# A change to a kernel

A Trainium2 kernel in raw Bass. Each change is traced through the code before it is run; then its result is given, and at the end why.

## The inputs

From the reference program:

~~~python
kernel_name = 'mk_conv_seq_d4_conv_nchw96_r2_73770f'
~~~

The reference program's inputs, by name, type and shape:

~~~text
x: float32 [8, 48, 64, 64]
L0_conv_r_m: float32 []
L0_conv_wh_m: float32 [48, 5]
L0_conv_ww_m: float32 [48, 5]
L0_conv_r_l: float32 []
L0_conv_wh_l: float32 [48, 5]
L0_conv_ww_l: float32 [48, 5]
L0_conv_w_fuse: float32 [48, 48]
L0_conv_bnf_g: float32 [48]
L0_conv_bnf_b: float32 [48]
L0_conv_bnf_m: float32 [48]
L0_conv_bnf_v: float32 [48]
L0_conv_dg_wh: float32 [48, 3]
L0_conv_dg_ww: float32 [48, 3]
L0_conv_dg_g: float32 [48]
L0_conv_dg_b: float32 [48]
L0_conv_dg_m: float32 [48]
L0_conv_dg_v: float32 [48]
L0_conv_act_a: float32 [48]
L0_conv_ca_w1: float32 [8, 48]
L0_conv_ca_g: float32 [8]
L0_conv_ca_b: float32 [8]
L0_conv_ca_m: float32 [8]
L0_conv_ca_v: float32 [8]
L0_conv_ca_a: float32 [8]
L0_conv_ca_wh: float32 [48, 8]
L0_conv_ca_ww: float32 [48, 8]
L1_conv_w_f: float32 [192, 96, 3, 3]
L1_conv_b_f: float32 [192]
L1_conv_w_b: float32 [192, 96, 3, 3]
L1_conv_b_b: float32 [192]
L1_conv_w_proj: float32 [48, 96]
L1_conv_gamma: float32 [48]
L1_conv_beta: float32 [48]
L2_conv_w_f: float32 [192, 96, 3, 3]
L2_conv_b_f: float32 [192]
L2_conv_w_b: float32 [192, 96, 3, 3]
L2_conv_b_b: float32 [192]
L2_conv_w_proj: float32 [48, 96]
L2_conv_gamma: float32 [48]
L2_conv_beta: float32 [48]
L3_conv_w1: float32 [288, 48]
L3_conv_g1: float32 [288]
L3_conv_b1: float32 [288]
L3_conv_m1: float32 [288]
L3_conv_v1: float32 [288]
L3_conv_wd: float32 [288, 1, 3, 3]
L3_conv_gd: float32 [288]
L3_conv_bd: float32 [288]
L3_conv_md: float32 [288]
L3_conv_vd: float32 [288]
L3_conv_w2: float32 [48, 288]
L3_conv_g2: float32 [48]
L3_conv_b2: float32 [48]
L3_conv_m2: float32 [48]
L3_conv_v2: float32 [48]
~~~

## The kernel

This version passes the check below. Parts that the changes do not touch are left out, as marked.

~~~python
import concourse.bass as bass
from concourse import mybir
from contextlib import ExitStack
import numpy as np
F32 = mybir.dt.float32
F32R = mybir.dt.float32r
I32 = mybir.dt.int32
ALU = mybir.AluOpType
ACT = mybir.ActivationFunctionType
AX = mybir.AxisListType
B, C, H, W = 8, 48, 64, 64
P = 128
HALF = 64
HB = B // 2
PAIRS = C // 2
BW = B * W
WP = W + 2
ROW = B * WP
HID = 6 * C
SETS_H = 3
REST = HID - 2 * P
QUARTERS = P // REST
QB = B // QUARTERS
W1_COLS = (2 + QUARTERS) * P
EPS = 1e-5
BANKS = 8
K_AX, K_DG = 5, 3
TAPS = 2 * K_AX + 1 + K_DG
OFFSETS = [*range(-2, 3), *range(-2, 3), 0, -1, 0, 1]
SPAN = 2 * H - 1
SETS = PAIRS + C
COLS = 2 * SETS
PER_BANK = 3
def wait(eng, sem, value):
    if isinstance(value, int) and value <= 0:
        return
    eng.wait_ge(sem, value)
def release(nc, sems):
    nc.clear_and_free_semaphores(sems)
    nc.all_engine_barrier()
def held(eng, value):
    return value if isinstance(value, int) else eng.snap(value)
def peeled(eng, count, body):
    body(0)
    with eng.Fori(1, count) as k:
        body(k)
def axial_filters(nc, D, ctx_hs):
    ctx = ExitStack()
    with ctx:
        sems = []
        ctx.callback(release, nc, sems)
        def sb(name, shape, dt=F32):
            return ctx.enter_context(nc.sbuf_tensor(name, shape, dt))
        def sem(name):
# ... lines 55 to 67 stand in the diff
        xr = sb("xr", [P, 2, BW])
        xc = sb("xc", [P, 2, 2, HB, H])
        stage = sb("stage", [P, 4, BW])
        ps = [ctx.enter_context(nc.psum_tensor(f"axps{i}", [P, BW], F32)) for i in range(BANKS)]
        loaded = sem("a_loaded")
        iota_done = sem("a_iota")
        hat_steps = sem("a_hat_steps")
        hat_ready = sem("a_hat_ready")
        built = sem("a_built")
        kept_a = sem("a_kept_act")
        kept_d = sem("a_kept_dve")
        x_in = [sem(f"a_x_in{s}") for s in range(2)]
        pair_copied = sem("a_pair_copied")
        filtered = sem("a_filtered")
        staged_a = sem("a_staged_act")
        staged_d = sem("a_staged_dve")
        stored = [sem(f"a_stored{s}") for s in range(4)]
        zeroed = sem("a_zeroed")
        groups = [list(range(i, min(i + PER_BANK, H))) for i in range(0, H, PER_BANK)]
        NG = len(groups)
        n_act, n_dve = (NG + 1) // 2, NG // 2
# ... lines 89 to 95 stand in the diff
                    sp.dma_start(xc[:, s], D["x_cols"][pair].rearrange("p (a b y) -> p a b y", a=2, b=HB)
                                 ).then_inc(x_in[s], 16)
                def step(k, last=False):
                    for s in range(2):
                        pair = held(sp, 2 * k + s)
                        ahead = held(sp, 2 * k + s + 2)
                        done = held(sp, 2 * k + s + 1)
                        sp.wait_ge(staged_a, done)
                        sp.wait_ge(staged_d, done)
                        sp.dma_start(D["mixed"][pair], stage[:, 2 * s, :]).then_inc(stored[2 * s], 16)
                        sp.dma_start(D["edged"][pair], stage[:, 2 * s + 1, :]).then_inc(stored[2 * s + 1], 16)
                        if not last:
                            load(ahead, s)
                for s in range(2):
                    load(s, s)
                with sp.Fori(0, PAIRS // 2 - 1) as k:
                    step(k)
                step(PAIRS // 2 - 1, last=True)
                for s in range(4):
                    sp.wait_ge(stored[s], 16 * (PAIRS // 2))
# ... lines 116 to 121 stand in the diff
                for n in range(0, NG, 2):
                    act.wait_ge(built, n + 1)
                    g = groups[n]
                    nc.scalar.activation(filt[:, :, g[0]:g[0] + len(g)],
                                         ps[n % BANKS][:, 0:COLS * len(g)].rearrange("p (i c) -> p c i", c=COLS),
                                         ACT.Copy).then_inc(kept_a, 1)
                def step(k):
                    for s in range(2):
                        act.wait_ge(filtered, 4 * k + 2 * s + 1)
                        wait(act, stored[2 * s], 16 * k)
                        nc.scalar.activation(stage[:, 2 * s, :], ps[2 * s][:, :], ACT.Copy).then_inc(staged_a, 1)
                peeled(act, PAIRS // 2, step)
            @block.vector
            def _(dve):
                nc.vector.memset(fy[:, :, :, :], 0.0).then_inc(hat_steps, 1)
                nc.vector.memset(fx[:, :, :, :, :], 0.0).then_inc(hat_steps, 1)
                dve.wait_ge(loaded, 32)
                dve.wait_ge(iota_done, 1)
                nc.vector.tensor_copy(dist[:, 0, :], disti[:, :]).then_inc(hat_steps, 1)
                nc.vector.tensor_scalar(radius[:, :], tapc[:, 1:2], 1.0, None, ALU.max).then_inc(hat_steps, 1)
                dve.wait_ge(hat_steps, 4)
                nc.vector.tensor_tensor(shift[:, :], radius[:, :], tapc[:, 0:1], ALU.mult).then_inc(hat_steps, 1)
                dve.wait_ge(hat_steps, 5)
                nc.vector.tensor_scalar(dist[:, 1, :], dist[:, 0, :], shift[:, 0:1], None, ALU.subtract).then_inc(hat_steps, 1)
                dve.wait_ge(hat_steps, 6)
                nc.vector.tensor_scalar(dist[:, 0, :], dist[:, 1, :], -1.0, 1.0, ALU.mult, ALU.add).then_inc(hat_steps, 1)
                nc.vector.tensor_scalar(dist[:, 2, :], dist[:, 1, :], 1.0, None, ALU.add).then_inc(hat_steps, 1)
                dve.wait_ge(hat_steps, 8)
                nc.vector.tensor_tensor(dist[:, 1, :], dist[:, 0, :], dist[:, 2, :], ALU.min).then_inc(hat_steps, 1)
                dve.wait_ge(hat_steps, 9)
                nc.vector.tensor_scalar(hat[:, :], dist[:, 1, :], 0.0, None, ALU.max).then_inc(hat_ready, 1)
                for n in range(1, NG, 2):
                    dve.wait_ge(built, n + 1)
                    g = groups[n]
                    nc.vector.tensor_copy(filt[:, :, g[0]:g[0] + len(g)],
                                          ps[n % BANKS][:, 0:COLS * len(g)].rearrange("p (i c) -> p c i", c=COLS)
                                          ).then_inc(kept_d, 1)
                dve.wait_ge(kept_a, n_act)
                dve.wait_ge(kept_d, n_dve)
                def copy_pair(pair, s):
                    for q in range(2):
                        for h in range(2):
                            lo = h * HALF
                            nc.vector.tensor_copy(fy[lo:lo + HALF, s, q, lo:lo + HALF].unsqueeze(1),
                                                  filt[lo:lo + HALF, bass.ds(pair + q * SETS, 1), :])
# ... lines 167 to 181 stand in the diff
                pe.wait_ge(hat_ready, 1)
                for n, g in enumerate(groups):
                    if n >= BANKS:
                        m = n - BANKS
# ... lines 186 to 193 stand in the diff
                pe.wait_ge(kept_d, n_dve)
                def step(k):
                    for s in range(2):
                        wait(pe, x_in[s], 32 * k + 32)
                        wait(pe, pair_copied, 2 * k + s + 1)
                        for q in range(2):
                            bank = ps[2 * s + q]
                            wait(pe, staged_d if q else staged_a, 2 * k + s - 1)
                            nc.tensor.matmul(bank[:, :], fy[:, s, q, :], xr[:, s, :],
                                             start=True, stop=False, skip_group_check=True)
                            for b in range(HB):
                                for h in range(2):
                                    mm = nc.tensor.matmul(bank[h * HALF:(h + 1) * HALF, b * P:(b + 1) * P],
                                                          xc[:, s, h, b, :], fx[:, s, q, h, :],
                                                          start=False, stop=True, skip_group_check=True)
                            mm.then_inc(filtered, 1)
                peeled(pe, PAIRS // 2, step)
def mix_channels(nc, D, hs):
    ctx = ExitStack()
    UNIT = 4
    UC = UNIT * HB * W
    with ctx:
        sems = []
        ctx.callback(release, nc, sems)
        def sb(name, shape, dt=F32):
            return ctx.enter_context(nc.sbuf_tensor(name, shape, dt))
        def sem(name):
            sems.append(nc.alloc_semaphore(name))
            return sems[-1]
        kept = hs[:, 0:H // 2, :].rearrange("p a n -> p (a n)").rearrange("p (u n) -> p u n", n=UC)
        mixed = sb("mixed_sb", [P, 2, UC])
        edged = sb("edged_sb", [P, 2, UC])
        scaled = sb("scaled", [P, 2, UC])
        total = sb("total", [P, 2, UC])
        minus = sb("minus", [P, 2, UC])
        wf = sb("wf", [P, P])
        par = sb("par", [P, 9])
        half_power = sb("half_power", [P, 2])
        var = sb("var", [P, 2])
        rs = sb("rs", [P, 2])
        scale = sb("scale", [P, 2])
        shift = sb("shift_bn", [P, 4])
        slope = sb("slope", [P, 1])
        ps = [ctx.enter_context(nc.psum_tensor(f"mxps{i}", [P, BW], F32)) for i in range(4)]
        loaded = sem("m_loaded")
        steps = sem("m_steps")
        consts = sem("m_consts")
        x_in = [sem(f"m_x_in{s}") for s in range(2)]
        zeroed = sem("m_zeroed")
        multiplied = sem("m_multiplied")
        affine = sem("m_affine")
        added = sem("m_added")
        negs = sem("m_negs")
        done = sem("m_done")
        with nc.Block() as block:
            @block.sync
            def _(sp):
                sp.dma_start(wf[:, :], D["w_fuse_T"]).then_inc(loaded, 16)
                sp.dma_start(par[:, :], D["mix_params"]).then_inc(loaded, 16)
                sp.wait_ge(zeroed, 2)
                def load(u, s):
                    for q, tile in (("mixed", mixed), ("edged", edged)):
                        src = D[q].rearrange("k (a y) (h n) -> k a y h n", a=2, h=2)
                        src = D[q + "_c"]
                        for h in range(2):
                            sp.dma_start(tile[h * HALF:h * HALF + C, s, :].rearrange("p (y n) -> p y n", y=UNIT),
                                         src[:, u, :, h, :]).then_inc(x_in[s], 16)
                def step(k):
                    for s in range(2):
                        u = held(sp, 2 * k + s)
                        used = held(sp, 2 * k + s - 1)
                        wait(sp, done, used)
                        load(u, s)
                peeled(sp, H // UNIT // 2, step)
            @block.gpsimd
            def _(pool):
# ... lines 270 to 272 left out
                pool.wait_ge(loaded, 32)
# ... lines 274 to 279 left out
                pool.tensor_tensor(shift[:, 0:2], par[:, 2:7:4], scale[:, :], ALU.mult).then_inc(steps, 1)
                pool.wait_ge(steps, 5)
                pool.tensor_tensor(shift[:, 2:4], par[:, 1:6:4], shift[:, 0:2], ALU.subtract).then_inc(steps, 1)
                pool.wait_ge(steps, 6)
                pool.tensor_tensor(shift[:, 0:1], shift[:, 2:3], shift[:, 3:4], ALU.add).then_inc(consts, 1)
                pool.tensor_scalar(slope[:, :], par[:, 8:9], -1.0, 0.0, ALU.add, ALU.add).then_inc(consts, 1)
            @block.tensor
            def _(pe):
                pe.wait_ge(loaded, 32)
                def step(k):
                    for s in range(2):
                        wait(pe, x_in[s], 64 * k + 64)
                        wait(pe, affine, 4 * k + 2 * s - 2)
                        for j in range(2):
                            nc.tensor.matmul(ps[2 * s + j][:, :], wf[0:HALF + C, :],
                                             mixed[0:HALF + C, s, j * BW:(j + 1) * BW],
                                             start=True, stop=True).then_inc(multiplied, 1)
                peeled(pe, H // UNIT // 2, step)
            @block.scalar
            def _(act):
                act.wait_ge(consts, 2)
                def step(k):
                    for s in range(2):
                        wait(act, done, 2 * k + s - 1)
                        for j in range(2):
                            act.wait_ge(multiplied, 4 * k + 2 * s + j + 1)
                            nc.scalar.activation(scaled[:, s, j * BW:(j + 1) * BW], ps[2 * s + j][:, :], ACT.Identity,
                                                 bias=shift[:, 0:1], scale=scale[:, 0:1]).then_inc(affine, 1)
                peeled(act, H // UNIT // 2, step)
            @block.vector
            def _(dve):
                dve.wait_ge(consts, 2)
                dve.wait_ge(zeroed, 2)
                def step(k):
                    for s in range(2):
                        dve.wait_ge(affine, 4 * k + 2 * s + 2)
                        dve.wait_ge(x_in[s], 64 * k + 64)
                        nc.vector.scalar_tensor_tensor(total[:, s, :], edged[:, s, :], scale[:, 1:2], scaled[:, s, :],
                                                       ALU.mult, ALU.add).then_inc(added, 1)
                        dve.wait_ge(added, 2 * k + s + 1)
                        nc.vector.tensor_scalar(minus[:, s, :], total[:, s, :], 0.0, slope[:, 0:1], ALU.min, ALU.mult
                                                ).then_inc(negs, 1)
                        dve.wait_ge(negs, 2 * k + s + 1)
                        nc.vector.tensor_tensor(kept[:, bass.ds(2 * k + s, 1), :].rearrange("p a n -> p (a n)"),
                                                minus[:, s, :], total[:, s, :], ALU.add).then_inc(done, 1)
                peeled(dve, H // UNIT // 2, step)
def coordinate_attention(nc, D, hs, out_rows):
    ctx = ExitStack()
    UNIT = 4
    with ctx:
        sems = []
        ctx.callback(release, nc, sems)
        def sb(name, shape, dt=F32):
            return ctx.enter_context(nc.sbuf_tensor(name, shape, dt))
# ... lines 334 to 349 left out
        loaded = sem("c_loaded")
        steps = sem("c_steps")
        consts = sem("c_consts")
# ... lines 353 to 362 left out
        with nc.Block() as block:
            @block.sync
            def _(sp):
                sp.dma_start(w1[:, :], D["ca_w1_T"]).then_inc(loaded, 16)
                sp.dma_start(wg[:, :, :], D["ca_wg_T"]).then_inc(loaded, 16)
                sp.dma_start(par[:, :], D["ca_params"]).then_inc(loaded, 16)
                def step(k):
                    for s in range(2):
                        u = held(sp, 2 * k + s)
                        ready = held(sp, 2 * k + s + 1)
                        sp.wait_ge(times_h, ready)
                        for h in range(2):
                            sp.dma_start(out_rows[u, :, :, h, :], xg[h * HALF:h * HALF + C, s]).then_inc(stored[s], 16)
                peeled(sp, H // UNIT // 2, step)
# ... lines 377 to 379 left out
            def _(pool):
                pool.memset(power[:, :], -0.5).then_inc(steps, 1)
                pool.wait_ge(loaded, 48)
# ... lines 383 to 389 left out
                pool.tensor_scalar(cs[:, 0:1], tmp[:, 2:3], 1.0 / W, 0.0, ALU.mult, ALU.add).then_inc(consts, 1)
                pool.wait_ge(steps, 5)
                pool.tensor_tensor(cs[:, 1:2], par[:, 1:2], tmp[:, 3:4], ALU.subtract).then_inc(consts, 1)
                pool.tensor_scalar(cs[:, 2:3], par[:, 4:5], -1.0, 0.0, ALU.add, ALU.add).then_inc(consts, 1)
            @block.tensor
            def _(pe):
                pe.wait_ge(loaded, 48)
                pe.wait_ge(summed, 2)
                for h in range(2):
                    lo = h * HALF
                    mm = nc.tensor.matmul(ps[0][lo:lo + HALF, :], w1[lo:lo + C, :],
                                          means[lo:lo + C, :, :].rearrange("p a n -> p (a n)"), start=True, stop=True)
                mm.then_inc(squeezed, 1)
                pe.wait_ge(zdone, 1)
                for a in range(2):
                    for h in range(2):
                        lo = h * HALF
                        mm = nc.tensor.matmul(ps[1][lo:lo + HALF, a * H * HB:(a + 1) * H * HB],
                                              wg[lo:lo + HALF, a, :], z[lo:lo + HALF, 2, a * H * HB:(a + 1) * H * HB],
# ... lines 409 to 411 left out
            def _(act):
                act.wait_ge(consts, 3)
# ... lines 414 to 418 left out
            def _(dve):
# ... lines 420 to 430 left out
                def step(k):
                    for s in range(2):
                        u = dve.snap(2 * k + s) if not isinstance(k, int) else 2 * k + s
                        nc.vector.tensor_tensor(xa[:, s], flat[:, bass.ds(u, 1)].rearrange("p a y n -> p (a y) n"),
                                                a_w.unsqueeze(1).broadcast_to([P, UNIT, HB * W]), ALU.mult).then_inc(times_w, 1)
                        dve.wait_ge(times_w, 2 * k + s + 1)
                        wait(dve, stored[s], 32 * k)
                        nc.vector.tensor_tensor(xg[:, s].rearrange("p y (b w) -> p (y b) w", b=HB),
                                                xa[:, s].rearrange("p y (b w) -> p (y b) w", b=HB),
                                                a_h[:, bass.ds(u, 1), :].rearrange("p a n -> p (a n)").unsqueeze(2).broadcast_to([P, UNIT * HB, W]),
                                                ALU.mult).then_inc(times_h, 1)
                peeled(dve, H // UNIT // 2, step)
def lstm_scans(nc, D, hs, rows_in, weights, tag):
# ... lines 444 to 446 left out
    parts = [slice(j * HB * W, (j + 1) * HB * W) for j in range(2)]
    with ctx:
        sems = []
        ctx.callback(release, nc, sems)
        def sb(name, shape, dt=F32):
            return ctx.enter_context(nc.sbuf_tensor(name + tag, shape, dt))
# ... lines 453 to 484 left out
        with nc.Block() as block:
            @block.sync
            def _(sp):
                sp.dma_start(w[:, :], D[weights]).then_inc(w_loaded, 16)
# ... lines 489 to 493 left out
                with sp.Fori(0, H // 2 - 1) as k:
# ... lines 495 to 503 left out
            def _(pool):
# ... lines 505 to 509 left out
                def step(k, last=False):
                    for s in range(2):
                        for d in range(2):
                            if d:
                                state_lo(2 * k + s, 2 * k + s, 0, s)
                            elif s:
                                state_lo(2 * k, k * -2 + (H - 1), 1, 0)
                            elif not (isinstance(k, int) and k == 0):
                                state_lo(2 * k - 1, k * -2 + H, 1, 1)
                            if not last:
                                split_lo(2 * k + s + 2, d, s)
# ... lines 521 to 537 left out
                with pool.Fori(1, H // 2 - 1) as k:
                    step(k)
                step(H // 2 - 1, last=True)
            @block.tensor
            def _(pe):
                pe.wait_ge(w_split, 2)
                with pe.Fori(0, H // 2) as k:
                    for s in range(2):
                        for d in range(2):
                            pe.wait_ge(x_lo[d], 2 * k + s + 1)
                            pe.wait_ge(h_hi[d], 2 * k + s + 1)
                            def taps(m, weight, part, first, last):
                                for t in range(3):
                                    mm = nc.tensor.matmul(ps[d][m][0:K, :], weight[:, d, m, t, :],
                                                          xh[0:K, d, s, part, :, t:t + W],
                                                          start=(first and t == 0), stop=(last and t == 2))
                                return mm
                            for m in range(2):
                                taps(m, w_hi, 0, True, False)
                                taps(m, w_lo, 0, False, False)
                            pe.wait_ge(h_lo[d], 2 * k + s + 1)
                            for m in range(2):
                                taps(m, w_hi, 1, False, True).then_inc(gates[d][m], 1)
            @block.scalar
            def _(act):
# ... lines 563 to 571 left out
                def step(k, last=False):
                    for s in range(2):
                        for d in range(2):
                            n, f = near[d], far[d]
                            act.wait_ge(gates[d][0], 2 * k + s + 1)
                            nc.scalar.activation(gate_if[0:K, d, :], ps[d][0][0:K, :], ACT.Sigmoid).then_inc(sig_if[d], 1)
                            act.wait_ge(gates[d][1], 2 * k + s + 1)
                            nc.scalar.activation(gate_g[n:n + C, d, :], ps[d][1][n:n + C, :], ACT.Tanh).then_inc(tanh_g[d], 1)
                            nc.scalar.activation(gate_g[f:f + C, d, :], ps[d][1][f:f + C, :], ACT.Sigmoid).then_inc(tanh_g[d], 1)
                            if not last:
                                split_hi(k + 1, d, s)
                            for j, part in enumerate(parts):
                                act.wait_ge(cells[d], 4 * k + 2 * s + (j + 3))
                                nc.scalar.activation(tanh_c[f:f + C, d, part], cell[f:f + C, d, part],
                                                     ACT.Tanh).then_inc(tanhs[d], 1)
                with act.Fori(0, H // 2 - 1) as k:
                    step(k)
                step(H // 2 - 1, last=True)
            @block.vector
            def _(dve):
# ... lines 592 to 604 left out
                def step(k, last=False):
# ... lines 606 to 631 left out
                with dve.Fori(0, H // 2 - 1) as k:
                    step(k)
                step(H // 2 - 1, last=True)
def project_and_norm(nc, D, hs, rows_in, rows_out, weights, params, tag):
# ... lines 636 to 639 left out
    with ctx:
        sems = []
        ctx.callback(release, nc, sems)
        def sb(name, shape, dt=F32):
            return ctx.enter_context(nc.sbuf_tensor(name + tag, shape, dt))
# ... lines 645 to 658 left out
        loaded = sem("p_loaded")
# ... lines 660 to 666 left out
        consts = sem("p_consts")
# ... lines 668 to 671 left out
        with nc.Block() as block:
            @block.sync
            def _(sp):
                sp.dma_start(w[:, :], D[weights]).then_inc(loaded, 16)
                sp.dma_start(par[:, :], D[params]).then_inc(loaded, 16)
                sp.dma_start(sumdif[:, :, :], D["sum_dif"]).then_inc(loaded, 16)
# ... lines 678 to 689 left out
            def _(pool):
# ... lines 691 to 699 left out
                pool.tensor_tensor(cs[:, 1:2], par[:, 1:2], tmp[:, 2:3], ALU.subtract).then_inc(consts, 1)
            @block.tensor
            def _(pe):
                pe.wait_ge(loaded, 48)
# ... lines 704 to 716 left out
            def _(act):
# ... lines 718 to 720 left out
                act.wait_ge(consts, 1)
                def step(y):
                    row = hs[0:K, bass.ds(y, 1), :].rearrange("p a n -> p (a n)")
                    nc.scalar.activation(row, row, ACT.Relu, bias=cs[0:K, 1:2], scale=cs[0:K, 0:1]).then_inc(normed, 1)
                with act.Fori(0, HH) as y:
                    step(y)
            @block.vector
            def _(dve):
# ... lines 729 to 740 left out
                def step(y):
                    row, x = (hs[0:K, bass.ds(y + n, 1), :].rearrange("p a n -> p (a n)") for n in (0, HH))
                    dve.wait_ge(normed, y + 1)
                    nc.vector.tensor_tensor(row, row, x, ALU.add).then_inc(valued, 1)
                with dve.Fori(0, HH) as y:
                    step(y)
def inverted_residual(nc, D, rows_in, out):
# ... lines 748 to 750 left out
    with ctx:
        sems = []
        ctx.callback(release, nc, sems)
        def sb(name, shape, dt=F32):
            return ctx.enter_context(nc.sbuf_tensor(name, shape, dt))
# ... lines 756 to 788 left out
        loaded = sem("b_loaded")
        cleared = sem("b_cleared")
        steps = sem("b_steps")
        consts = sem("b_consts")
# ... lines 793 to 813 left out
        with nc.Block() as block:
            @block.sync
            def _(sp):
                for tile, name in ((w1, "b_w1_T"), (wd, "b_wd"), (w2, "b_w2_T"), (bn_hid, "b_bn_hid"), (bn_out, "b_bn_out")):
                    ap = tile[tuple(slice(None) for _ in tile.shape)]
                    sp.dma_start(ap, D[name]).then_inc(loaded, 16)
# ... lines 820 to 834 left out
                def step(k, last=False):
                    for u in range(RING):
                        s = u // 2
                        ahead = held(sp, k * RING + (u + RING))
                        used = held(sp, k * RING + (u + 1))
                        done = held(sp, k * 2 + (s - 1))
                        y, y1 = held(sp, k * RING + (2 * s - 4)), held(sp, k * RING + (2 * s - 3))
                        r, r1 = held(sp, k * RING + 2 * s), held(sp, k * RING + (2 * s + 1))
                        if not last:
                            sp.wait_ge(x_lo, used)
                            load_x(ahead, u)
                        if u % 2 and not (isinstance(k, int) and k == 0):
                            sp.wait_ge(final, done)
                            store(y, y1, s)
                            load_r(r, r1, s)
                step(0)
                with sp.Fori(1, H // RING - 1) as k:
                    step(k)
                step(H // RING - 1, last=True)
# ... lines 854 to 859 left out
            def _(pool):
# ... lines 861 to 871 left out
                pool.wait_ge(loaded, 80)
# ... lines 873 to 883 left out
                pool.tensor_tensor(cs[:, 1].rearrange("p a g -> p (a g)"), flat(1), tmp[:, 2, :], ALU.subtract).then_inc(consts, 1)
# ... lines 885 to 892 left out
                pool.tensor_tensor(cso[:, 1:2], bn_out[:, 1:2], tmp[:, 2, 0:1], ALU.subtract).then_inc(consts, 1)
# ... lines 894 to 898 left out
                def split_lo(count, s, lows=0):
                    pool.wait_ge(x_hi, count)
                    wait(pool, rows_lo, lows)
                    half = slice(HALF, K)
# ... lines 903 to 908 left out
                def step(k, last=False):
                    for u in range(RING):
                        if last and u == 2:
                            pool.wait_ge(depth_t, H - 2)
                            pool.wait_ge(taps_v, 18 * (H - 2))
                            for t in (hidden_v, hidden_r):
                                pool.memset(t[:, 0], 0.0).then_inc(rows_v, 1)
                            pool.memset(hidden_t[:, 0, 0].bitcast(F32), 0.0).then_inc(rows_hi, 1)
                            pool.memset(hidden_t[:, 0, 1].bitcast(F32), 0.0).then_inc(rows_lo, 1)
                        elif not last or u < 2:
                            low_parts((u + 2) % RING, k * RING + (u + 3), H if last else k * RING + (u + RING))
                        if not last:
                            split_lo(k * RING + (u + RING + 1), u, k * RING + (u + 3))
                step(0)
                with pool.Fori(1, H // RING - 1) as k:
                    step(k)
                step(H // RING - 1, last=True)
            @block.tensor
            def _(pe):
                pe.wait_ge(w_split, 2)
                pe.wait_ge(cleared, 8)
                def expand(y, s):
                    pe.wait_ge(x_lo, y + 1)
                    wait(pe, rows_whole, y)
# ... lines 933 to 942 left out
                def depthwise(y, s):
                    pe.wait_ge(rows_hi, y + 2)
                    wait(pe, squashed, 3 * y - 5)
# ... lines 946 to 954 left out
                def reduce_pair(j, s):
                    pe.wait_ge(squashed, j * 6 + 6)
                    wait(pe, affine, j - 1)
# ... lines 958 to 970 left out
                def step(k, first=False, last=False):
                    for u in range(RING):
                        if not last or u < 2:
                            expand(k * RING + (u + 2), (u + 2) % RING)
                        depthwise(k * RING + u, u)
                        if u == 0 and not first:
                            reduce_pair(k * 2 - 1, 1)
                        if u == 2:
                            reduce_pair(k * 2, 0)
                step(0, first=True)
                with pe.Fori(1, H // RING - 1) as k:
                    step(k)
                step(H // RING - 1, last=True)
                reduce_pair(H // 2 - 1, 1)
            @block.scalar
            def _(act):
                act.wait_ge(consts, 2)
                act.wait_ge(cleared, 8)
                def hidden(y, s):
                    act.wait_ge(expanded, y + 1)
                    wait(act, depth_t, y - 2)
                    wait(act, taps_v, 18 * y - 36)
                    wait(act, rows_lo, y - 1)
# ... lines 994 to 1000 left out
                def squash(y, s, rows_reduced):
# ... lines 1002 to 1004 left out
                    wait(act, reduced, rows_reduced)
# ... lines 1006 to 1010 left out
                def affine_rows(j, s):
                    act.wait_ge(reduced, j + 1)
                    wait(act, final, j - 1)
                    nc.scalar.activation(scaled[:, s, :], ps3[s][:, :], ACT.Identity, bias=cso[:, 1:2],
                                         scale=cso[:, 0:1]).then_inc(affine, 1)
                def split_hi(k, s):
                    act.wait_ge(x_in[s], 32 * k + 32)
                    wait(act, expanded, k * RING + (s - RING + 1))
# ... lines 1019 to 1024 left out
                def step(k, first=False, last=False):
                    for u in range(RING):
                        if not last or u < 2:
                            hidden(k * RING + (u + 2), (u + 2) % RING)
                        if not last:
                            split_hi(k + 1, u)
                        squash(k * RING + u, u, k * 2 + (u // 2 - 1))
                        if u % 2 == 0 and not (first and u == 0):
                            affine_rows(k * 2 + (u // 2 - 1), (u // 2 - 1) % 2)
                step(0, first=True)
                with act.Fori(1, H // RING - 1) as k:
                    step(k)
                step(H // RING - 1, last=True)
                affine_rows(H // 2 - 1, 1)
            @block.vector
            def _(dve):
                dve.wait_ge(loaded, 80)
# ... lines 1042 to 1053 left out
                def depthwise(y, s):
                    dve.wait_ge(rows_v, 2 * y + 4)
                    wait(dve, squashed, 3 * y - 3)
                    for t in range(9):
                        dy, dx = t // 3 - 1, t % 3
                        for i, (rows, total, g) in enumerate(((hidden_v, acc_v, 0), (hidden_r, acc_r, 2))):
                            sums = total[:, s % 2, :].rearrange("p (b w) -> p b w", w=W)
                            src = rows[:, slot(s + dy), :, dx:dx + W]
# ... lines 1062 to 1066 left out
                            nxt.then_inc(taps_v, 1)
                def finish(j, s, earlier):
                    dve.wait_ge(affine, j + 1)
                    dve.wait_ge(r_in[s], 32 * earlier + 32)
                    wait(dve, stored[s], 32 * earlier)
                    nc.vector.tensor_tensor(o[:, s, :], scaled[:, s, :], res[:, s, :], ALU.add).then_inc(final, 1)
                def step(k):
                    for u in range(RING):
                        depthwise(k * RING + u, u)
                        if u == 1 and not (isinstance(k, int) and k == 0):
                            finish(k * 2 - 1, 1, k - 1)
                        if u == 3:
                            finish(k * 2, 0, k)
                step(0)
                step(1)
                with dve.Fori(2, H // RING) as k:
                    step(k)
                finish(H // 2 - 1, 1, H // RING - 1)
def build(nc, D, out, stop=99):
    ctx = ExitStack()
    with ctx:
        hs_ctx = ctx.enter_context(ExitStack())
        hs = hs_ctx.enter_context(nc.sbuf_tensor("hs", [P, H, BW], F32))
        mixed = nc.dram_tensor("mixed", (PAIRS, P, BW), F32, kind="Internal").ap()
        edged = nc.dram_tensor("edged", (PAIRS, P, BW), F32, kind="Internal").ap()
        D = dict(D, mixed=mixed, edged=edged)
        for q in ("mixed", "edged"):
            D[q + "_c"] = D[q].rearrange("k (a u y) (h n) -> (k a) u y h n", a=2, y=4, h=2)
        rows = [nc.dram_tensor(f"rows{i}", (H, C, BW), F32, kind="Internal").ap() for i in range(3)]
        units = rows[0].rearrange("(u y) c (h n) -> u c y h n", y=4, h=2)
        axial_filters(nc, D, hs)
        if stop >= 2:
            mix_channels(nc, D, hs)
        if stop >= 3:
            coordinate_attention(nc, D, hs, units)
        for n, layer in enumerate(("l1", "l2")):
            if stop >= 4 + n:
                lstm_scans(nc, D, hs, rows[n], layer + "_w", "_" + layer)
                project_and_norm(nc, D, hs, rows[n], rows[n + 1], layer + "_proj_T", layer + "_params", "_" + layer)
        if stop == 99:
            hs_ctx.close()
            inverted_residual(nc, D, rows[2], out)
        if stop < 99:
            d = ctx.enter_context(nc.semaphore("dbg"))
            with nc.Block() as block:
                @block.sync
                def _(sp):
                    if stop == 1:
                        sp.dma_start(out.rearrange("a c b w -> (a c b w)"), mixed.rearrange("a b c -> (a b c)")).then_inc(d, 16)
                    if stop == 2:
                        of = out.rearrange("a c b w -> (a c b w)").rearrange("(c n) -> c n", c=2 * C)
                        for h in range(2):
                            sp.dma_start(of[h * C:(h + 1) * C], hs[h * HALF:h * HALF + C, 0:H // 2, :].rearrange("p a n -> p (a n)")).then_inc(d, 16)
                    if stop >= 3:
                        sp.dma_start(out.rearrange("y c b w -> y c (b w)"), rows[stop - 3]).then_inc(d, 16)
                    sp.wait_ge(d, 32 if stop == 2 else 16)
def halves(rows, n=HALF):
    rows = np.asarray(rows)
    out = np.zeros((P,) + rows.shape[1:], rows.dtype)
    out[0:rows.shape[0]] = rows
    out[HALF:HALF + rows.shape[0]] = rows
    return out
def layout(inputs):
    g = {k: np.asarray(v) for k, v in inputs.items()}
    f = np.float32
    x = g["x"]
    A = {}
# ... lines 1134 to 1157 stand in the diff
        wf[lo:lo + C, lo:lo + C] = L["w_fuse"].T
    A["w_fuse_T"] = wf
    A["mix_params"] = halves(np.stack([L[k] for k in ("bnf_g", "bnf_b", "bnf_m", "bnf_v", "dg_g", "dg_b", "dg_m", "dg_v", "act_a")], 1))
    w1 = np.zeros((C, HALF), f)
    w1[:, 0:8] = L["ca_w1"].T
    A["ca_w1_T"] = halves(w1)
    wg = np.zeros((8, 2, HALF), f)
    wg[:, 0, 0:C] = L["ca_wh"].T
    wg[:, 1, 0:C] = L["ca_ww"].T
    A["ca_wg_T"] = halves(wg)
    A["ca_params"] = halves(np.stack([L[k] for k in ("ca_g", "ca_b", "ca_m", "ca_v", "ca_a")], 1))
    for layer in ("l1", "l2"):
        Q = {k[8:]: v for k, v in g.items() if k.startswith(layer.upper() + "_conv_")}
        K = HALF + C
        w = np.zeros((K, 2, 2, 3, K), f)
        for d, (wd, bd, near, far) in enumerate(((Q["w_f"], Q["b_f"], 0, HALF), (Q["w_b"], Q["b_b"], HALF, 0))):
            mid = wd[:, :, 1, :].reshape(4, C, 2 * C, 3)
            for m, (a, b) in enumerate(((0, 1), (2, 3))):
                for gate, col in ((a, near), (b, far)):
                    w[near:near + C, d, m, :, col:col + C] = mid[gate, :, C:].transpose(1, 2, 0)
                    w[far:far + C, d, m, :, col:col + C] = mid[gate, :, :C].transpose(1, 2, 0)
                    w[C, d, m, 1, col:col + C] = bd.reshape(4, C)[gate]
        A[layer + "_w"] = w.reshape(K, -1)
        wp = np.zeros((K, HALF), f)
        wp[0:C, 0:C] = Q["w_proj"][:, 0:C].T
        wp[HALF:K, 0:C] = Q["w_proj"][:, C:].T
        A[layer + "_proj_T"] = wp
        A[layer + "_params"] = halves(np.stack([Q["gamma"], Q["beta"]], 1))
    Q = {k[8:]: v for k, v in g.items() if k.startswith("L3_conv_")}
    def sets(rows):
        return np.stack([rows[0:P], rows[P:2 * P], np.concatenate([rows[2 * P:]] * QUARTERS)], 1)
    w1 = np.zeros((HALF + C, 2 + QUARTERS, P), f)
    w2 = np.zeros((P, 2 + QUARTERS, HALF), f)
    for g in range(2):
        w1[0:C, g] = w1[HALF:, g] = Q["w1"][g * P:(g + 1) * P].T
        w2[:, g, 0:C] = Q["w2"][:, g * P:(g + 1) * P].T
    for q in range(QUARTERS):
        own = slice(q * REST, (q + 1) * REST)
        w1[0:C, 2 + q, own] = w1[HALF:, 2 + q, own] = Q["w1"][2 * P:].T
        w2[own, 2 + q, 0:C] = Q["w2"][:, 2 * P:].T
    A["b_w1_T"] = w1.reshape(HALF + C, W1_COLS)
    A["b_w2_T"] = w2
    A["b_wd"] = sets(Q["wd"].reshape(HID, 9))
    A["b_bn_hid"] = np.stack([np.stack([sets(Q[p + n]) for n in "1d"], 1) for p in "gbmv"], 1)
    A["b_bn_out"] = halves(np.stack([Q[p + "2"] for p in "gbmv"], 1))
    sd = np.zeros((P, 2, P), f)
    for p in range(P):
        sd[p, 0, p] = sd[p, 0, (p + HALF) % P] = 0.5
        sd[p, 1, p], sd[p, 1, (p + HALF) % P] = 0.5, -0.5
    A["sum_dif"] = sd
    return {k: np.ascontiguousarray(v) for k, v in A.items()}
STOP = 99
def kernel(**inputs):
    import concourse.bacc as bacc
    from concourse.bass_utils import run_bass_kernel_spmd
    nc = bacc.Bacc("TRN2", target_bir_lowering=False, num_devices=1)
    arrays = layout(inputs)
    D = {k: nc.dram_tensor("in_" + k, a.shape, mybir.dt.from_np(a.dtype), kind="ExternalInput").ap() for k, a in arrays.items()}
    out = nc.dram_tensor("out_rows", (H, C, B, W), F32, kind="ExternalOutput").ap()
    build(nc, D, out, STOP)
    r = run_bass_kernel_spmd(nc, [{"in_" + k: a for k, a in arrays.items()}], core_ids=[0])
    return np.ascontiguousarray(r.results[0]["out_rows"].transpose(2, 1, 0, 3))
~~~

## The check

Each version is built for the chip and then run in the instruction-level simulator with its race detector on. The run must end, and the outputs must be finite and agree with the reference within bounds. A version can fail by a data race, a semaphore race, a deadlock, NaN or inf, wrong values, a read of memory that it has not written, or a refusal by the build. The simulator fills memory that was never written with NaN and refuses most reads of bytes that still belong to an earlier tile.

## Change 1, to the kernel above

~~~diff
--- before.py
+++ after.py
@@ -55,13 +55,14 @@
             sems.append(nc.alloc_semaphore(name))
             return sems[-1]
         hs = ctx_hs
-        taps = sb("taps", [TAPS, 2, COLS])
-        tapc = sb("tapc", [TAPS, 2])
-        shift = sb("shift", [TAPS, 1])
-        radius = sb("radius", [TAPS, 1])
-        disti = sb("disti", [TAPS, SPAN], I32)
-        dist = sb("dist", [TAPS, 3, SPAN])
-        hat = sb("hat", [TAPS, SPAN])
+        TR = 32 + TAPS
+        taps = sb("taps", [TR, COLS])
+        tapc = sb("tapc", [TR, 2])
+        shift = sb("shift", [TR, 1])
+        radius = sb("radius", [TR, 1])
+        disti = sb("disti", [TR, SPAN], I32)
+        dist = sb("dist", [TR, 3, SPAN])
+        hat = sb("hat", [TR, SPAN])
         filt = sb("filt", [P, COLS, H])
         fy = sb("fy", [P, 2, 2, P])
         fx = sb("fx", [P, 2, 2, 2, P])
@@ -89,7 +90,7 @@
         with nc.Block() as block:
             @block.sync
             def _(sp):
-                sp.dma_start(taps[:, :, :], D["tap_table"]).then_inc(loaded, 16)
+                sp.dma_start(taps[:, :], D["tap_table"]).then_inc(loaded, 16)
                 sp.dma_start(tapc[:, :], D["tap_consts"]).then_inc(loaded, 16)
                 def load(pair, s):
                     sp.dma_start(xr[:, s, :], D["x_rows"][pair]).then_inc(x_in[s], 16)
@@ -116,6 +117,7 @@
             @block.gpsimd
             def _(pool):
                 pool.iota(disti[:, :], [[1, SPAN]], base=-(H - 1), channel_multiplier=0).then_inc(iota_done, 1)
+                pool.wait_ge(iota_done, 1)
                 pool.memset(hs[32:64, :, :], 0.0).then_inc(zeroed, 1)
             @block.scalar
             def _(act):
@@ -167,15 +169,19 @@
                             last = nc.vector.tensor_copy(fx[lo:lo + HALF, s, q, :, lo:lo + HALF],
                                                          filt[lo:lo + HALF, bass.ds(2 * pair + (q * SETS + PAIRS), 2), :])
                     last.then_inc(pair_copied, 1)
-                def step(k):
-                    for s in range(2):
-                        wait(dve, filtered, 4 * k - 4 + 2 * s + 2)
-                        copy_pair(2 * k + s, s)
+                def step(k, last=False):
                     for s in range(2):
                         dve.wait_ge(filtered, 4 * k + 2 * s + 2)
                         wait(dve, stored[2 * s + 1], 16 * k)
                         nc.vector.tensor_copy(stage[:, 2 * s + 1, :], ps[2 * s + 1][:, :]).then_inc(staged_d, 1)
-                peeled(dve, PAIRS // 2, step)
+                        if not last:
+                            copy_pair(2 * k + (s + 2), s)
+                for s in range(2):
+                    copy_pair(s, s)
+                step(0)
+                with dve.Fori(1, PAIRS // 2 - 1) as k:
+                    step(k)
+                step(PAIRS // 2 - 1, last=True)
             @block.tensor
             def _(pe):
                 pe.wait_ge(loaded, 32)
@@ -186,8 +192,9 @@
                         pe.wait_ge(kept_d if m % 2 else kept_a, m // 2 + 1)
                     for r, i in enumerate(g):
                         for h in range(2):
+                            rows = slice(32 * h, 32 * h + TAPS)
                             mm = nc.tensor.matmul(ps[n % BANKS][h * HALF:(h + 1) * HALF, r * COLS:(r + 1) * COLS],
-                                                  hat[:, H - 1 - i:2 * H - 1 - i], taps[:, h, :], start=(r == 0), stop=True,
+                                                  hat[rows, H - 1 - i:2 * H - 1 - i], taps[rows, :], start=(r == 0), stop=True,
                                                   skip_group_check=True)
                     mm.then_inc(built, 1)
                 pe.wait_ge(kept_a, n_act)
@@ -1134,24 +1141,26 @@
     A["x_rows"] = x.reshape(B, PAIRS, 2, H, W).transpose(1, 2, 3, 0, 4).reshape(PAIRS, P, BW)
     A["x_cols"] = x.reshape(HB, 2, PAIRS, 2, H, W).transpose(2, 1, 5, 3, 0, 4).reshape(PAIRS, P, 2 * HB * H)
     L = {k[8:]: v for k, v in g.items() if k.startswith("L0_conv_")}
-    table = np.zeros((TAPS, 2, COLS), f)
+    table = np.zeros((32 + TAPS, COLS), f)
     for h in range(2):
         ay, ax = slice(0, PAIRS), slice(PAIRS, SETS)
         ey, ex = slice(SETS, SETS + PAIRS), slice(SETS + PAIRS, COLS)
-        table[0:5, h, ay] = L["wh_m"][h::2].T
-        table[5:10, h, ay] = L["wh_l"][h::2].T
-        table[0:5, h, ax] = L["ww_m"].T
-        table[5:10, h, ax] = L["ww_l"].T
-        table[10, h, ay] = 2.0
-        table[10, h, ey] = 1.0
-        table[11:14, h, ey] = L["dg_wh"][h::2].T
-        table[11:14, h, ex] = L["dg_ww"].T
+        rows = table[32 * h:32 * h + TAPS]
+        rows[0:5, ay] = L["wh_m"][h::2].T
+        rows[5:10, ay] = L["wh_l"][h::2].T
+        rows[0:5, ax] = L["ww_m"].T
+        rows[5:10, ax] = L["ww_l"].T
+        rows[10, ay] = 2.0
+        rows[10, ey] = 1.0
+        rows[11:14, ey] = L["dg_wh"][h::2].T
+        rows[11:14, ex] = L["dg_ww"].T
     A["tap_table"] = table
-    consts = np.zeros((TAPS, 2), f)
-    consts[:, 0] = OFFSETS
-    consts[:, 1] = 1.0
-    consts[0:5, 1] = L["r_m"]
-    consts[5:10, 1] = L["r_l"]
+    consts = np.zeros((32 + TAPS, 2), f)
+    for lo in (0, 32):
+        consts[lo:lo + TAPS, 0] = OFFSETS
+        consts[lo:lo + TAPS, 1] = 1.0
+        consts[lo:lo + 5, 1] = L["r_m"]
+        consts[lo + 5:lo + 10, 1] = L["r_l"]
     A["tap_consts"] = consts
     wf = np.zeros((P, P), f)
     for lo in (0, HALF):
~~~

### Trace

1. The hunks, in order.
 - Hunk 1: `taps` goes from [14, 2, 144] to [46, 144]. `tapc`, `shift`, `radius`, `disti`, `dist` and `hat` go from 14 to `TR` = 32 + 14 = 46 partitions.
 - Hunk 2: the DMA of `tap_table` takes a 2-D destination; semaphore `loaded`.
 - Hunk 3: Pool waits for `iota_done` before the memset of `hs[32:64]`.
 - Hunk 4: the DVE loop is reordered. `copy_pair` runs two pairs ahead, after the staging copy; `peeled` becomes step(0), a Fori over 1..10 and step(11, last). Buffers `fy`, `fx`, `stage`; banks 1 and 3; semaphores `filtered`, `stored[1]`, `stored[3]`, `staged_d`, `pair_copied`.
 - Hunk 5: the filter-building matmuls use partitions 0..13 for h=0 and 32..45 for h=1, in all eight banks.
 - Hunk 6: the host tables take shapes (46, 144) and (46, 2).

2. Space and shapes. PAIRS = 24, SETS = 72, COLS = 144. `taps` falls from 1152 to 576 bytes per partition. The other tiles keep their bytes per partition, since the allocator reserves all 128 partitions anyway, so space shrinks. Both DMA ends are (46, 144), and `tapc` is (46, 2) on both sides. This closes.

3. Are rows 14..31 ever undefined? The table and `consts` are `np.zeros` of 46 rows, so the gap is loaded as zeros. `disti[:, :]` is written by iota on all 46 partitions. On the gap `radius` = max(0, 1) = 1 and `shift` = 0, so `dist` and `hat` are finite there, and no matmul reads the gap rows. Rows 32..45 receive OFFSETS (14 entries), 1.0, and then `r_m` and `r_l` at 32..36 and 37..41. They match rows 0..13.

4. Host values. `rows = table[32 * h:32 * h + TAPS]` is a view, so the assignments reach `table`. `rows[0:5, ay]` takes `L["wh_m"][h::2].T`, shape (5, 24), as the old `table[0:5, h, ay]` did. Rows 5..9, 10 and 11..13 correspond one to one. For h=1 the old product was hat[0:14] with taps[:, 1]; the new one is hat[32:46] with taps[32:46], the same numbers. The local name `rows` in the PE closure replaces nothing read in the printed lines.

5. Are the new matmul operands legal? For h=1, `hat[rows, H-1-i:2H-1-i]` is [14, 64] at start partition 32, `taps[rows, :]` is [14, 144] at start 32, and the output is 64 partitions from 64. Both inputs start together, at one of 0/32/64/96, and 14 rows fit in the strip. The column position 64 was already used. With i=63 the slice is 0..63; with i=0 it is 63..126, inside SPAN = 127. The output columns reach 3*144 = 432 of 512. This closes.

6. Do the two row tiles collide in a bank? Row tile 0 writes only partitions 0..63, and row tile 32 writes only 64..127. The Trainium skill's PSUM page measures the collision of two row tiles for one bank × quadrant, and also quotes the vendor guide, which words the ban per bank. Here no quadrant of a bank is ever written by both row tiles: for r = 0, 1, 2 quadrants 0 and 1 always come from row tile 0. The vendor wording leaves a small doubt. `coordinate_attention` has the same structure in `ps[0][lo:lo + HALF, :]` with `w1[lo:lo + C, :]`, row tiles 0 and 64 into one bank and disjoint halves, with nothing between them. On the measured bank × quadrant rule the access is clean.

7. Accumulation bits. `start=(r == 0)` clears the bank for the quadrants written, separately for each h. r=1 and r=2 write disjoint columns whose bits are clear, so they overwrite. h=1's start does not touch quadrants 0 and 1.

8. Is `mm.then_inc(built, 1)` on the h=1 matmul enough to cover the h=0 one, now in another row tile? The skill's TensorE page states that matmuls start and end in program order even when they run concurrently in different tiles, and calls one increment on the last sound. ACT and DVE wait `built` ≥ n+1. This closes.

9. Pool. The iota increments `iota_done` to 1, and then Pool waits for 1. DVE also waits for 1. Nothing else increments it, and the iota itself has no wait, so no cycle arises. The memset of `hs` touches nothing in the filter path.

10. DVE, prologue. After `kept_a` and `kept_d`, `copy_pair(0, 0)` and `copy_pair(1, 1)` write slots 0 and 1 of `fy` and `fx`. The memsets of those tiles were covered by `hat_steps` ≥ 4 earlier on DVE. `pair_copied` becomes 2, and PE pairs 0 and 1 need 1 and 2.

11. DVE, step 0. For s=0 it waits `filtered` ≥ 2: pair 0, both q. The wait on `stored[1]` is for 0 and is skipped. Bank 1 goes to `stage[:, 1]`, `staged_d` = 1, then `copy_pair(2, 0)` overwrites slot 0. Could PE still read slot 0? Its last reader is pair 0's q=1 group, whose last matmul brings `filtered` to 2, and earlier matmuls finish before it. For s=1, `filtered` ≥ 4, then `copy_pair(3, 1)`. This closes the slot reuse.

12. Middle trip k=5. For s=0: `filtered` ≥ 22 = 2*10+2, pair 10 done; `stored[1]` ≥ 80 means five stores of that slot, the last being pair 8. After staging, `staged_d` = 11 and `copy_pair(12, 0)` makes `pair_copied` 13. PE for pair 12 (k=6, s=0) waits `pair_copied` ≥ 13, and `staged_d` ≥ 11 before rewriting bank 1. Both match.

13. Last trips. At k=10 the copies are pairs 22 and 23, bringing `pair_copied` to 24. Index `2*23 + 72 + 24` = 142 with length 2 ends at 144, within COLS. At k=11 `filtered` ≥ 46 and 48, and PE issues 24*2 = 48. `stored` ≥ 176 is met by eleven stores. SP's final `staged_d` demand is 24, and DVE gives 24. `last` in `copy_pair` is its own local, distinct from step's parameter.

14. Is there a cycle? PE pair p needs `pair_copied` p+1, which needs pair p-2 filtered and staged. Staging pair p-2 needs the store of pair p-4, which needs ACT and DVE staging of p-4. The input load of pair p needs both stagings of p-2. Every dependence goes to an earlier pair, so no cycle forms.

15. Semaphore ambiguity. The store for trip k on `stored[2s+1]` is issued after `staged_d` ≥ 2k+s+1, and DVE reached that only after `stored` ≥ 16k. So one DMA at a time is in flight on that semaphore. Input loads wait for both stagings before reusing a slot.

16. Weighing. The riskiest access is the pair of row tiles writing one bank in hunk 5. It closes on the disjoint slices `h * HALF:(h + 1) * HALF` and in-order completion. The next is the early `copy_pair`, closed by `dve.wait_ge(filtered, 4 * k + 2 * s + 2)`. No fault was found, so the forecast is a pass.

Verdict before the run: it passes the check (chance of passing: 90 in 100).

### Result

The version passed the check.

## Why change 1 passed

A near version failed with a data race:

~~~text
RaceCondition: Serialization hazard (Pool instruction with Q7 core 2 writing SBUF partitions 32-47 then Pool instruction with Q7 core 0 writing SBUF partitions 32-47): the earlier instruction is Pool instruction #6 and engine Pool is only synchronized with Pool instructions through #4 when the current instruction issues; two Q7 cores both reading, or both writing, the same 16 SBUF partitions at the same time can corrupt data and hang the Pool engine (seen on trn2 hardware). Make the Pool engine wait for the earlier instruction's completion before it issues the current one.
Earlier instruction:
[cut]
~~~

From that version to this one:

~~~diff
--- before.py
+++ after.py
@@ -118,4 +118,5 @@
             def _(pool):
                 pool.iota(disti[:, :], [[1, SPAN]], base=-(H - 1), channel_multiplier=0).then_inc(iota_done, 1)
+                pool.wait_ge(iota_done, 1)
                 pool.memset(hs[32:64, :, :], 0.0).then_inc(zeroed, 1)
             @block.scalar
~~~

The easiest place to break is the Pool queue. `TR = 32 + TAPS` is 46, so `pool.iota(disti[:, :], ...)` now writes partitions 0..45, where it wrote 0..13 before. Q7 cores are counted from the operand's start partition, so the iota uses cores 0, 1 and 2, and core 2 writes partitions 32..45.

The next Pool instruction, `pool.memset(hs[32:64, :, :], 0.0)`, starts at partition 32, so its core 0 writes 32..47. The tensors differ, but two cores write the same 16-partition group. The deciding rule comes from the message: such writes must not run at the same time, and Pool must wait for the earlier instruction's completion. The GPSIMD page adds that consecutive Pool instructions are no barrier between the cores.

`pool.wait_ge(iota_done, 1)` orders the two. The near version differs only by lacking that line. Its message names core 2 and then core 0 on partitions 32-47, which fits the iota followed by the memset. The cut text does not print the instructions, but the one added line stands between these two and removes the fault. The passing kernel before the change needed no wait: its iota used core 0 on 0..13, and the memset's cores 0 and 1 wrote 32..63.

The moved `copy_pair` stays safe through `dve.wait_ge(filtered, 4 * k + 2 * s + 2)`.

The trace in hindsight. The forecast was right, but the trace missed the real risk. Step 9 checked `iota_done` only for counts and cycles, and closed with "touches nothing in the filter path". That is true of the bytes, but it does not ask which Q7 cores serve partitions 32..47.
Step 16 is false in "The riskiest access is the pair of row tiles writing one bank": the near version shows the Pool pair fails once its wait is gone.
The counts recompute correctly, among them 22, 80, 11 and 13 in step 12 and 142, 46, 48 and 176 in step 13.
Step 6 left a doubt over row tiles in one bank. The checker accepts it; the chip under the vendor's per-bank wording was not run.

To carry over. When a change widens a Pool operand past 16 partitions, map each core from its start partition and compare with the neighbouring Pool instructions. If different cores write the same 16 partitions, look for a completion wait between them, even when the tensors differ.
